# A change to a kernel

A Trainium2 kernel in raw Bass. Each change is traced through the code before it is run; then its result is given, and at the end why.

## The inputs

From the reference program:

~~~python
kernel_name = 'mk_seq_preln_d1_jaxref_r2_b5c8cb'
~~~

The reference program's inputs, by name, type and shape:

~~~text
L0_attn_x: float32 [4, 2048, 512]
L0_attn_conv_w: float32 [512, 1, 4]
L0_attn_conv_b: float32 [512]
L0_attn_Win: float32 [512, 80]
L0_attn_b_in: float32 [80]
L0_attn_Wout: float32 [16, 512]
L0_attn_b_out: float32 [512]
L0_attn_A_log: float32 [16]
L0_ffn_w_router: float32 [512, 64]
L0_ffn_b_router: float32 [64]
L0_ffn_we_gate: float32 [64, 512, 256]
L0_ffn_we_up: float32 [64, 512, 256]
L0_ffn_we_down: float32 [64, 256, 512]
L0_ffn_ws_gate: float32 [512, 256]
L0_ffn_ws_up: float32 [512, 256]
L0_ffn_ws_down: float32 [256, 512]
~~~

## The kernel

This version passes the check below. Parts that the changes do not touch are left out, as marked.

~~~python
from contextlib import ExitStack
import concourse.bass as bass
from concourse import mybir
ALU = mybir.AluOpType
ACT = mybir.ActivationFunctionType
AX = mybir.AxisListType
F32 = mybir.dt.float32
F32R = mybir.dt.float32r
BF16 = mybir.dt.bfloat16
I32 = mybir.dt.int32
U32 = mybir.dt.uint32
P = 128
B, L, D = 4, 2048, 512
T = B * L
DC = D // P
N_STATE, TAPS = 16, 4
PROJ = 3 * N_STATE
E, F, TOPK = 64, 256, 8
FC = F // P
# ... lines 20 to 24 left out
ROW = D + E
NB = T // P
TILES = T * TOPK // P + E
TABLE = (TILES // P + 1) * P
SUB = 4
WSLOTS = 4
UNROLL, SHORT = 8, 4
# ... lines 32 to 34 left out
def after(eng, sem, count):
    if not isinstance(count, int) or count > 0:
# ... lines 37 to 42 left out
def constants(nc, k):
    with ExitStack() as ctx:
        ahead_i = ctx.enter_context(nc.sbuf_tensor("ahead_i", [NB, NB], I32))
        ahead = ctx.enter_context(nc.sbuf_tensor("ahead", [NB, NB], F32))
# ... lines 47 to 61 left out
        def _(pool):
            nc.gpsimd.memset(k.bias_raw[:], 0.0).then_inc(cleared, 1)
            nc.gpsimd.memset(k.ident[:], 0.0).then_inc(cleared, 1)
            nc.gpsimd.memset(k.tri[:], 1.0).then_inc(cleared, 1)
            nc.gpsimd.memset(k.neg_tri[:], -1.0).then_inc(cleared, 1)
# ... lines 67 to 78 left out
            for tri in (k.tri, k.neg_tri):
                nc.gpsimd.affine_select(out=tri[:], in_=tri[:], compare_op=ALU.is_ge, fill=0.0,
                                        base=0, pattern=[[1, P]], channel_multiplier=-1).then_inc(made, 1)
        @block.vector
        def _(dve):
# ... lines 84 to 87 left out
            nc.vector.tensor_scalar(ahead[:], ahead_i[:], 0.0, None, ALU.max)
# ... lines 89 to 96 left out
            nc.vector.tensor_copy(k.ahead[:], ahead[:])
            nc.vector.tensor_scalar(k.is_ahead[:], ahead[:], 1.0, None, ALU.min)
# ... lines 99 to 110 left out
        def _(sp):
# ... lines 112 to 121 left out
            sp.dma_start(k.out[T:T + P, :], k.zeros[:, 0:D]).then_inc(k.zeros_stored, 16)
def ssm_inputs(nc, k):
    QT = 4
    QL = L // QT
    HB = 64
    with ExitStack() as ctx:
        def sb(name, shape, dt=F32):
            return ctx.enter_context(nc.sbuf_tensor(name, shape, dt))
        def ps(name, shape, dt=F32):
            return ctx.enter_context(nc.psum_tensor(name, shape, dt))
        def sem(name):
            return ctx.enter_context(nc.semaphore("a_" + name))
        x_in = sb("a_x", [P, SUB, D])
# ... lines 135 to 138 left out
        xn = sb("a_xn", [P, SUB, D])
# ... lines 140 to 149 left out
        turned = [ps(f"a_turned{i}", [P, DC, P]) for i in range(4)]
        product = [ps(f"a_product{i}", [P, QL]) for i in range(2)]
        bias_ps = ps("a_bias_ps", [P, 1])
# ... lines 153 to 173 left out
        def _(sp):
# ... lines 175 to 182 left out
            def batch(b):
                for q in range(QT):
                    for s in range(SUB):
                        sp.wait_ge(normed, NT * b + SUB * q + s + 1)
                        sp.dma_start(x_in[:, s, :], k.x_blocks[b, SUB * q + s]).then_inc(x_loaded[s], 16)
# ... lines 188 to 197 left out
        def _(v):
# ... lines 199 to 222 left out
            with v.Fori(0, B * QT) as n:
                for s in range(SUB):
                    v.wait_ge(x_loaded[s], 16 * n + 16)
                    nc.vector.bn_stats(stats[:, s, :], x_in[:, s, :])
# ... lines 227 to 232 left out
                for s in range(SUB):
                    v.wait_ge(turned_done, SUB * n + s + 1)
                    nc.vector.tensor_scalar(xn[:, s, :], x_in[:, s, :], moments[:, s, 0:1], rstd[:, s:s + 1],
                                            ALU.subtract, ALU.mult).then_inc(normed, 1)
        @block.tensor
        def _(pe):
# ... lines 239 to 241 left out
            for c in range(DC):
                last = nc.tensor.matmul(bias_ps[0:PROJ, :], win48[:, c, :], conv_b[:, c:c + 1],
                                        start=(c == 0), stop=(c == DC - 1))
            last.then_inc(bias_summed, 1)
            def turn(b, q):
                for s in range(SUB):
# ... lines 248 to 250 left out
                    for c in range(DC):
                        last = nc.tensor.transpose(turned[s][:, c, :], xn[:, s, c * P:(c + 1) * P], k.ident[:])
                    last.then_inc(turned_done, 1)
            def project(b, q):
                pe.wait_ge(xnT_ready, NT * b + min(SUB * (q + 1) + 1, NT) + SUB)
                pe.wait_ge(proj_ready, QT * b + q + 1)
                for pair in range(2):
                    for c in range(DC):
                        at = QL * q + 2 * pair
                        last = nc.tensor.matmul(product[q % 2][:], wtap[:, pair, c, :], xnT[:, c, at:at + QL],
                                                start=(pair == 0 and c == 0), stop=(pair == 1 and c == DC - 1))
                last.then_inc(product_done, 1)
# ... lines 263 to 269 left out
        def _(act):
            for j, w in enumerate((k.ws_gate, k.ws_up)):
                act.dma_start(k.w_gu[:, j, :, :], w.rearrange("(p c) f -> p c f", c=DC)).then_inc(k.shared_loaded, 16)
            act.dma_start(k.w_down[:], k.ws_down.rearrange("(p c) d -> p c d", c=FC)).then_inc(k.shared_loaded, 16)
# ... lines 274 to 292 left out
            def batch(b):
# ... lines 294 to 299 left out
                nc.scalar.copy(proj[0:PROJ, L - 1:L], b48[:]).then_inc(last_set, 1)
# ... lines 301 to 306 left out
def scan_states(nc, k):
    R = B * N_STATE
    H = L // 2
    with ExitStack() as ctx:
        def sb(name, shape, dt=F32):
            return ctx.enter_context(nc.sbuf_tensor("s_" + name, shape, dt))
        def sem(name):
            return ctx.enter_context(nc.semaphore("s_" + name))
# ... lines 315 to 378 left out
        def _(act):
            act.wait_ge(k.shared_loaded, 16 * 4)
            nc.scalar.copy(k.w_gu_high[:], k.w_gu[:]).then_inc(w_high_ready, 1)
            nc.scalar.copy(k.w_down_high[:], k.w_down[:]).then_inc(w_high_ready, 1)
            act.wait_ge(k.wout_loaded, 16 * (4 * B + 1))
            nc.scalar.copy(k.wout_high[:], k.wout_raw[:]).then_inc(w_high_ready, 1)
            nc.scalar.copy(k.wout_low[R:P], k.bias_raw[R:P]).then_inc(w_high_ready, 1)
# ... lines 386 to 396 left out
            for late in range(2):
                act.wait_ge(states_made, late + 1)
                for copy in range(2):
                    nc.scalar.copy(k.states[0:R, copy, H * late:H * late + H],
# ... lines 401 to 466 left out
def token_tiles(nc, k):
    G = L // P
    with ExitStack() as ctx:
        def sb(name, shape, dt=F32):
            return ctx.enter_context(nc.sbuf_tensor("t_" + name, shape, dt))
        def ps(name, shape, dt=F32):
            return ctx.enter_context(nc.psum_tensor("t_" + name, shape, dt))
        def sem(name):
            return ctx.enter_context(nc.semaphore("t_" + name))
        x_in = sb("x_in", [P, SUB, D])
        chs = sb("chs", [P, 2, 2, P], F32R)
        x1 = sb("x1", [P, 2, SUB, D])
# ... lines 479 to 483 left out
        xn = sb("xn", [P, 2, SUB, D])
# ... lines 485 to 490 left out
        hT_high = sb("hT_high", [P, 2, FC, P], F32R)
        hT_low = sb("hT_low", [P, 2, FC, P], F32R)
        y_out = sb("y_out", [P, SUB, D])
        scores = sb("scores", [P, 2, SUB, E])
        biased = sb("biased", [P, SUB, E])
        hi4 = sb("hi4", [P, SUB, GROUPS, 4])
        lo4 = sb("lo4", [P, SUB, GROUPS, 4])
        hi2 = sb("hi2", [P, SUB, GROUPS, 2])
        mid2 = sb("mid2", [P, SUB, GROUPS, 2])
        lo2 = sb("lo2", [P, SUB, GROUPS, 2])
        hi1 = sb("hi1", [P, SUB, GROUPS])
        mid1 = sb("mid1", [P, SUB, GROUPS])
        lo1 = sb("lo1", [P, SUB, GROUPS])
        gscore = sb("gscore", [P, SUB, GROUPS])
        gsorted = sb("gsorted", [P, SUB, GROUPS])
        g_above = sb("g_above", [P, SUB, GROUPS])
        g_tied = sb("g_tied", [P, SUB, GROUPS])
        n_above = sb("n_above", [P, SUB])
        ones8 = sb("ones8", [P, GROUPS])
        g_rank = sb("g_rank", [P, SUB, GROUPS])
        g_open = sb("g_open", [P, SUB, GROUPS])
        masked = sb("masked", [P, SUB, E])
        top = sb("top", [P, SUB, TOPK])
        struck = sb("struck", [P, SUB, E])
        chosen = sb("chosen", [P, 2, SUB, E], BF16)
        picked = sb("picked", [P, SUB, E])
        partial = sb("partial", [P, SUB, E // 2])
        total = sb("total", [P, SUB])
# ... lines 519 to 532 stand in the diff
        x1_made = sem("x1_made")
        var_ready = sem("var_ready")
        rstd_ready = sem("rstd_ready")
        shift_ready = sem("shift_ready")
        normed = sem("normed")
        xn_stored = [sem(f"xn_stored{i}") for i in range(2)]
        xt_done = sem("xt_done")
        xT_ready = sem("xT_ready")
        xT_high_ready = sem("xT_high_ready")
        xT_low_ready = sem("xT_low_ready")
        r_done = sem("r_done")
        scored = sem("scored")
        gu_done = sem("gu_done")
        sig_ready = sem("sig_ready")
        h_made = sem("h_made")
        ht_done = sem("ht_done")
        hT_high_ready = sem("hT_high_ready")
        hT_low_ready = sem("hT_low_ready")
        o_done = sem("o_done")
        out_made = sem("out_made")
        out_stored = [sem(f"out_stored{i}") for i in range(SUB)]
        chosen_ready = sem("chosen_ready")
        weights_ready = sem("weights_ready")
        weights_stored = sem("weights_stored")
        counted = sem("counted")
        counts_kept = sem("counts_kept")
        counts_stored = [sem(f"counts_stored{i}") for i in range(2)]
        ranks_loaded = sem("ranks_loaded")
        block = ctx.enter_context(nc.Block())
        rows = k.rows[0:T, :].rearrange("(b j p) d -> b j p d", j=G, p=P)
        out = k.out[0:T, :].rearrange("(b j p) d -> b j p d", j=G, p=P)
        def walk(eng, step):
            def pair(n, first, last):
                for half in range(2):
                    g = 2 * n + half
                    behind = half if first else 2
                    ahead = 1 - half if last else 2
                    for s in range(SUB):
                        step(g, half, s, behind, ahead)
            pair(0, True, False)
            pair(1, False, False)
            with eng.Fori(2, G // 2 - 1) as n:
                pair(n, False, False)
            pair(G // 2 - 1, False, True)
        @block.sync
        def _(sp):
            def load_x(g, s):
                sp.wait_ge(x1_made, SUB * g + s + 1)
                sp.dma_start(x_in[:, s, :], k.x_blocks[s, g]).then_inc(x_loaded[s], 16)
            def store_xn(g, half, s):
                sp.wait_ge(normed, SUB * g + s + 1)
                sp.dma_start(rows[s, g, :, 0:D], xn[:, half, s, :]).then_inc(xn_stored[half], 16)
            def store_weights(g):
                sp.wait_ge(weights_ready, g + 1)
                for s in range(SUB):
                    sp.dma_start(rows[s, g, :, D:ROW], weights[:, s, :]).then_inc(weights_stored, 16)
            def store_counts(g, half):
                sp.wait_ge(counts_kept, g + 1)
                sp.dma_start(k.counts[bass.ds(SUB * g, SUB)].rearrange("s e t -> e s t"), counts[:, half]) \
                    .then_inc(counts_stored[half], 16)
            def load_ranks(at, to):
                sp.dma_start(k.ranks[at:to, :, 0:P], k.counts[at:to]).then_inc(ranks_loaded, 16)
# ... lines 595 to 597 left out
            def step(g, half, s, behind, ahead):
                if ahead >= 2:
                    load_x(g + 2, s)
                if ahead >= 1 and s >= 2:
# ... lines 602 to 617 left out
            for s in (SUB - 2, SUB - 1):
                store_out(G - 1, s)
            for half in range(2):
                sp.wait_ge(counts_stored[half], 16 * (G // 2 - 1))
            load_ranks(0, SUB * (G - 2))
            for half, g in enumerate((G - 2, G - 1)):
                store_counts(g, half)
            for half in range(2):
                sp.wait_ge(counts_stored[half], 16 * G // 2)
            load_ranks(SUB * (G - 2), NB)
            for g in (G - 2, G - 1):
                store_weights(g)
            for s in range(SUB):
                sp.wait_ge(out_stored[s], 16 * G)
            for half in range(2):
                sp.wait_ge(xn_stored[half], 16 * SUB * G // 2)
            sp.wait_ge(weights_stored, 16 * SUB * G)
            sp.wait_ge(ranks_loaded, 32)
        @block.gpsimd
        def _(pool):
# ... lines 638 to 641 left out
            def weigh(g, half):
                pool.wait_ge(chosen_ready, g + 1)
                after(pool, weights_ready, g)
                nc.gpsimd.tensor_tensor(picked[:], scores[:, half], chosen[:, half], ALU.mult)
# ... lines 646 to 654 left out
                nc.gpsimd.tensor_scalar(total[:], partial[:, :, 0], 1e-20, 1.0 / ROUTED_SCALE, ALU.add, ALU.mult)
                pool.drain()
                nc.gpsimd.tensor_tensor(total[:], total[:], inverse[:], ALU.pow)
                pool.drain()
                after(pool, weights_stored, 16 * SUB * g)
                nc.gpsimd.tensor_tensor(weights[:], picked[:], total[:].unsqueeze(2).to_broadcast([P, SUB, E]),
                                        ALU.mult).then_inc(weights_ready, 1)
            def step(g, half, s, behind, ahead):
                if s == 1 and ahead >= 1:
                    deviation(g + 1)
                if s == SUB - 1 and behind >= 1:
                    weigh(g - 1, 1 - half)
            nc.gpsimd.memset(inverse[:], -1.0)
            pool.drain()
            deviation(0)
            walk(pool, step)
            weigh(G - 1, 1)
        @block.tensor
        def _(pe):
            pe.sem_inc(xt_done, 2 * SUB)
            pe.sem_inc(gu_done, 2)
            pe.sem_inc(ht_done, 2)
            pe.sem_inc(o_done, 2)
            def ssm_out(g, half, s):
                if s == 0:
                    pe.wait_ge(chs_ready, g + 1)
# ... lines 681 to 688 stand in the diff
                                 stop=True).then_inc(y_done, 1)
            def turn_x(g, half, s):
                i = SUB * g + s
                pe.wait_ge(normed, i + 1)
                pe.wait_ge(xT_low_ready, i + 1)
                chunks = xn[:, half, s, :].rearrange("p (q c) -> p c q", c=DC)
                for c in range(DC):
                    last = nc.tensor.transpose(ps_x[:, c, :], chunks[:, c, :], k.ident[:])
                last.then_inc(xt_done, 1)
            def gate_up(g, s, turned):
                i = SUB * g + s
                pe.wait_ge(xT_high_ready, i + 2)
                pe.wait_ge(h_made, i + 1)
                for j, (x, w) in enumerate(((xT_high, k.w_gu_high), (xT_high, k.w_gu_low), (xT_low, k.w_gu_high))):
                    if x is xT_low:
                        if turned:
                            turn_h(*turned)
                        pe.wait_ge(xT_low_ready, i + 2)
                    for c in range(DC):
                        last = nc.tensor.matmul(ps_gu[s % 2][:], x[:, s % 2, c, :], w[:, :, c, :],
                                                start=(j == 0 and c == 0), stop=(j == 2 and c == DC - 1))
                last.then_inc(gu_done, 1)
            def route(g, s):
                i = SUB * g + s
                pe.wait_ge(xT_ready, i + 2)
                pe.wait_ge(scored, i + 1)
                for c in range(DC):
                    last = nc.tensor.matmul(ps_r[:, s, :], xT[:, s % 2, c, :],
                                            k.w_r[:, c, :], start=(c == 0), stop=(c == DC - 1))
                last.then_inc(r_done, 1)
            def down(g, s):
                i = SUB * g + s
                pe.wait_ge(hT_high_ready, i + 2)
                pe.wait_ge(out_made, i + 1)
                for j, (x, w) in enumerate(((hT_high, k.w_down_high), (hT_high, k.w_down_low), (hT_low, k.w_down_high))):
                    if x is hT_low:
                        pe.wait_ge(hT_low_ready, i + 2)
                    for c in range(FC):
                        last = nc.tensor.matmul(ps_o[:], x[:, s % 2, c, :], w[:, c, :],
                                                start=(j == 0 and c == 0), stop=(j == 2 and c == FC - 1))
                last.then_inc(o_done, 1)
            def turn_h(g, s):
                i = SUB * g + s
                pe.wait_ge(h_made, i + 3)
                pe.wait_ge(hT_low_ready, i + 1)
                chunks = h[:, s % 2, :].rearrange("p (q c) -> p c q", c=FC)
                for c in range(FC):
                    last = nc.tensor.transpose(ps_h[:, c, :], chunks[:, c, :], k.ident[:])
                last.then_inc(ht_done, 1)
            def count(g, half):
                pe.wait_ge(chosen_ready, g + 1)
                after(pe, counts_kept, g)
                for s in range(SUB):
                    if s > 0:
                        previous = chosen[:, half, s - 1, :]
                    elif not isinstance(g, int) or g > 0:
# ... lines 745 to 754 stand in the diff
                    ssm_out(g + 1, 1 - half, 2 * s)
                if s < SUB - 1:
                    after_this = (g, half, s + 1)
                elif ahead >= 1:
                    after_this = (g + 1, 1 - half, 0)
                else:
                    after_this = None
                if after_this:
                    turn_x(*after_this)
                if s < 2 and ahead >= 1:
                    ssm_out(g + 1, 1 - half, 2 * s + 1)
                if s > 0:
                    previous = (g, s - 1)
                elif behind >= 1:
                    previous = (g - 1, SUB - 1)
                else:
                    previous = None
                gate_up(g, s, previous)
                if after_this:
                    route(after_this[0], after_this[2])
                if previous:
                    down(*previous)
                if s == SUB - 1 and behind >= 1:
                    count(g - 1, 1 - half)
            for s in range(SUB):
                ssm_out(0, 0, s)
# ... lines 781 to 783 left out
            turn_h(G - 1, SUB - 1)
            down(G - 1, SUB - 1)
            count(G - 1, 1)
        @block.scalar
        def _(act):
# ... lines 789 to 791 left out
            act.sem_inc(hT_high_ready, 1)
            def copy_states(g, half):
                after(act, y_done, SUB * (g - 1))
                nc.scalar.copy(chs[:, half], k.states[:, :, bass.ds(P * g, P)].bitcast(F32)).then_inc(chs_ready, 1)
            def normalize(g, half, s):
                if s == 0:
                    act.wait_ge(shift_ready, g + 1)
                    after(act, xn_stored[half], 8 * SUB * (g - half))
                act.wait_ge(xt_done, SUB * g + s + 1)
                nc.scalar.activation(xn[:, half, s, :], x1[:, half, s, :], ACT.Identity, bias=shift[:, s:s + 1],
                                     scale=rstd[:, s:s + 1]).then_inc(normed, 1)
            def keep_x(g, s):
                i = SUB * g + s
                act.wait_ge(xt_done, i + 1 + 2 * SUB)
                act.wait_ge(gu_done, i + 1)
                nc.scalar.copy(xT[:, s % 2], ps_x[:]).then_inc(xT_ready, 1)
                nc.scalar.copy(xT_high[:, s % 2], ps_x[:]).then_inc(xT_high_ready, 1)
            def sigmoid(g, s):
                i = SUB * g + s
                act.wait_ge(gu_done, i + 3)
                act.wait_ge(h_made, i + 1)
                nc.scalar.activation(sig[:, s % 2, :], ps_gu[s % 2][:, 0, :], ACT.Sigmoid).then_inc(sig_ready, 1)
            def score(g, half, s):
                i = SUB * g + s
                act.wait_ge(r_done, i + 1)
                if s == 0:
                    after(act, weights_ready, g - 1)
                nc.scalar.activation(scores[:, half, s, :], ps_r[:, s, :], ACT.Sigmoid).then_inc(scored, 1)
            def keep_h(g, s):
# ... lines 821 to 839 stand in the diff
                    keep_x(g + 1, 0)
                if s > 0:
                    keep_h(g, s - 1)
                elif behind >= 1:
                    keep_h(g - 1, SUB - 1)
                sigmoid(g, s)
                if s < SUB - 1:
# ... lines 847 to 852 stand in the diff
                normalize(0, 0, s)
            keep_x(0, 0)
            for s in range(2, SUB):
                normalize(0, 0, s)
            score(0, 0, 0)
            walk(act, step)
            keep_h(G - 1, SUB - 1)
            for half in range(2):
                keep_counts(G - 2 + half, half)
        @block.vector
        def _(v):
            v.sem_inc(x1_made, SUB)
            v.sem_inc(h_made, 2)
            v.sem_inc(out_made, 1)
            v.sem_inc(xT_low_ready, 1)
            v.sem_inc(hT_low_ready, 1)
            nc.vector.memset(ones8[:], 1.0)
# ... lines 870 to 877 stand in the diff
                    nc.vector.bn_stats(stats[:, s, :], x1[:, half, s, :])
            def variance():
                v.drain()
                for s in range(SUB):
                    nc.vector.bn_aggr(moments[:, s, :], stats[:, s, :])
                v.drain()
                nc.vector.tensor_scalar(var_eps[:], moments[:, :, 1], LN_EPS, None, ALU.add).then_inc(var_ready, 1)
            def shifts(g):
                v.wait_ge(rstd_ready, g + 1)
                nc.vector.scalar_tensor_tensor(out=shift[:], in0=moments[:, :, 0], scalar=-1.0, in1=rstd[:],
                                               op0=ALU.mult, op1=ALU.mult).then_inc(shift_ready, 1)
            def keep_low(g, s):
                i = SUB * g + s
                v.wait_ge(xT_high_ready, i + 2)
                v.wait_ge(gu_done, i + 1)
                nc.vector.tensor_tensor(xT_low[:, s % 2], ps_x[:], xT_high[:, s % 2].bitcast(F32),
                                        ALU.subtract).then_inc(xT_low_ready, 1)
            def keep_h_low(g, s):
# ... lines 896 to 902 stand in the diff
                v.wait_ge(sig_ready, i + 1)
                nc.vector.tensor_tensor(silu[:, s % 2, :], sig[:, s % 2, :], ps_gu[s % 2][:, 0, :], ALU.mult)
                v.drain()
                v.wait_ge(ht_done, i + 1)
                nc.vector.tensor_tensor(h[:, s % 2, :], silu[:, s % 2, :], ps_gu[s % 2][:, 1, :],
                                        ALU.mult).then_inc(h_made, 1)
            def finish(g, half, s):
                i = SUB * g + s
                v.wait_ge(o_done, i + 3)
                after(v, out_stored[s], 16 * g)
                nc.vector.tensor_tensor(y_out[:, s, :], x1[:, half, s, :], ps_o[:], ALU.add).then_inc(out_made, 1)
            def group_scores(g, half):
                v.wait_ge(scored, SUB * (g + 1) + SUB)
                nc.vector.tensor_tensor(biased[:], scores[:, half], k.router_bias[:].unsqueeze(1).to_broadcast(
                    [P, SUB, E]), ALU.add)
                v.drain()
                b4 = biased[:].rearrange("p s (g e) -> p (s g) e", e=GSIZE)
                flat = lambda a: a[:].rearrange("p s g e -> p (s g) e")
                nc.vector.tensor_tensor(flat(hi4), b4[:, :, 0:4], b4[:, :, 4:8], ALU.max)
                nc.vector.tensor_tensor(flat(lo4), b4[:, :, 0:4], b4[:, :, 4:8], ALU.min)
                v.drain()
                nc.vector.tensor_tensor(flat(hi2), flat(hi4)[:, :, 0:2], flat(hi4)[:, :, 2:4], ALU.max)
                nc.vector.tensor_tensor(flat(mid2), flat(hi4)[:, :, 0:2], flat(hi4)[:, :, 2:4], ALU.min)
                nc.vector.tensor_tensor(flat(lo2), flat(lo4)[:, :, 0:2], flat(lo4)[:, :, 2:4], ALU.max)
                v.drain()
                nc.vector.tensor_tensor(flat(lo2), flat(lo2), flat(mid2), ALU.max)
                nc.vector.tensor_tensor(hi1[:], hi2[:, :, :, 0], hi2[:, :, :, 1], ALU.max)
                nc.vector.tensor_tensor(mid1[:], hi2[:, :, :, 0], hi2[:, :, :, 1], ALU.min)
                v.drain()
                nc.vector.tensor_tensor(lo1[:], lo2[:, :, :, 0], lo2[:, :, :, 1], ALU.max)
                v.drain()
                nc.vector.tensor_tensor(lo1[:], lo1[:], mid1[:], ALU.max)
                v.drain()
                nc.vector.tensor_tensor(gscore[:], hi1[:], lo1[:], ALU.add)
            def open_groups():
                v.drain()
                for s in range(SUB):
                    nc.vector.max(gsorted[:, s, :], gscore[:, s, :])
                v.drain()
                fourth = gsorted[:, :, TOP_GROUPS - 1:TOP_GROUPS].to_broadcast([P, SUB, GROUPS])
                nc.vector.tensor_tensor(g_above[:], gscore[:], fourth, ALU.is_gt)
                nc.vector.tensor_tensor(g_tied[:], gscore[:], fourth, ALU.is_equal)
                v.drain()
                nc.vector.tensor_reduce(n_above[:], g_above[:], AX.X, ALU.add)
                v.drain()
                for s in range(SUB):
                    nc.vector.tensor_tensor_scan(g_rank[:, s, :], ones8[:], g_tied[:, s, :], n_above[:, s:s + 1],
                                                 ALU.mult, ALU.add)
                v.drain()
                nc.vector.scalar_tensor_tensor(out=g_tied[:], in0=g_rank[:], scalar=float(TOP_GROUPS), in1=g_tied[:],
                                               op0=ALU.is_le, op1=ALU.mult)
                v.drain()
                nc.vector.tensor_tensor(g_open[:], g_above[:], g_tied[:], ALU.add)
            def choose(g, half):
                v.drain()
                nc.vector.tensor_tensor(
                    masked[:].rearrange("p s (g e) -> p (s g) e", e=GSIZE),
                    biased[:].rearrange("p s (g e) -> p (s g) e", e=GSIZE),
                    g_open[:].rearrange("p s g -> p (s g)").unsqueeze(2).to_broadcast([P, SUB * GROUPS, GSIZE]),
                    ALU.mult)
                v.drain()
                for s in range(SUB):
                    nc.vector.max(top[:, s, :], masked[:, s, :])
                v.drain()
                for s in range(SUB):
                    nc.vector.match_replace(struck[:, s, :], top[:, s, :], masked[:, s, :], NEG)
                v.drain()
                after(v, counted, g)
                after(v, weights_ready, g - 1)
                nc.vector.tensor_tensor(chosen[:, half], struck[:], masked[:], ALU.not_equal).then_inc(chosen_ready, 1)
            def step(g, half, s, behind, ahead):
                if s < 2 and ahead >= 1:
                    residual(g + 1, 1 - half, 2 * s)
                if s >= 2:
                    finish(g, half, s - 2)
                elif behind >= 1:
                    finish(g - 1, 1 - half, s + 2)
                if s == 1 and behind >= 1:
                    v.drain()
                if s < 2 and ahead >= 1:
                    residual(g + 1, 1 - half, 2 * s + 1)
# ... lines 984 to 991 stand in the diff
                    keep_low(g + 1, 0)
                if s > 0:
                    keep_h_low(g, s - 1)
# ... lines 995 to 1000 stand in the diff
                    elif s == 1:
                        open_groups()
                    elif s == 2:
                        choose(g - 1, 1 - half)
            for s in range(SUB):
                residual(0, 0, s)
            spread(0, 0, range(SUB))
            variance()
            shifts(0)
            keep_low(0, 0)
            walk(v, step)
            group_scores(G - 1, 1)
            keep_h_low(G - 1, SUB - 1)
            open_groups()
            finish(G - 1, 1, SUB - 2)
            choose(G - 1, 1)
            finish(G - 1, 1, SUB - 1)
def tile_table(nc, k):
    Q = TILES // P + 1
    with ExitStack() as ctx:
        def sb(name, shape, dt=F32):
            return ctx.enter_context(nc.sbuf_tensor("q_" + name, shape, dt))
        ones = sb("ones", [P, E])
        begun_i = sb("begun_i", [P, E], I32)
        tiles = sb("tiles", [P, E])
        used = sb("used", [P, E])
        upto = sb("upto", [P, E])
        last = sb("last", [P, 1])
        this = sb("this", [P, Q])
        before = sb("before", [P, Q])
        expert = sb("expert", [P, Q])
        order = sb("order", [P, Q])
        order_before = sb("order_before", [P, Q])
        first = sb("first", [P, Q])
        order_i = sb("order_i", [P, Q], I32)
        place_i = sb("place_i", [P, Q], I32)
        place = sb("place", [P, Q])
        new = sb("new", [P, Q])
        scrap = sb("scrap", [P, 5 * Q, E])
        alive = sb("alive", [P, Q])
        start = sb("start", [P, Q])
# ... lines 1042 to 1052 left out
        def ps(name, shape):
            return ctx.enter_context(nc.psum_tensor("q_" + name, shape, F32))
        ps_total = ps("ps_total", [P, E])
        ps_base = ps("ps_base", [E, NB])
        ps_step = ps("ps_step", [NB, E])
        ps_turned = ps("ps_turned", [E, 2, P])
        ps_begin = [ps(f"ps_begin{i}", [NB, 512]) for i in range(2)]
        ps_first = [ps(f"ps_first{i}", [P, 512]) for i in range(2)]
# ... lines 1061 to 1070 left out
        def _(v):
# ... lines 1072 to 1083 left out
            nc.vector.tensor_scalar(last[:], upto[:, E - 1:E], -1.0, None, ALU.add)
            nc.vector.tensor_scalar(before[:], k.tile_f[:], -1.0, None, ALU.add)
            v.drain()
            nc.vector.tensor_scalar(this[:], k.tile_f[:], last[:], None, ALU.min)
            nc.vector.tensor_scalar(before[:], before[:], last[:], None, ALU.min)
            nc.vector.tensor_scalar(alive[:], k.tile_f[:], last[:], None, ALU.is_le)
            nc.vector.tensor_scalar(this_row[:], k.tile_row[0:E, :], last[0:E, :], None, ALU.min)
# ... lines 1091 to 1144 left out
        def _(pe):
            totals = k.ranks[:, :, P - 1]
            nc.tensor.matmul(ps_total[:], k.left[:], totals, start=True, stop=True).then_inc(totalled, 1)
            nc.tensor.matmul(ps_base[:], totals, k.ahead[:], start=True, stop=True).then_inc(totalled, 1)
# ... lines 1149 to 1166 left out
def expert_tiles(nc, k):
# ... lines 1168 to 1171 left out
    with ExitStack() as ctx:
        def sb(name, shape, dt=F32):
            return ctx.enter_context(nc.sbuf_tensor("e_" + name, shape, dt))
        def ps(name, shape, dt=F32):
            return ctx.enter_context(nc.psum_tensor("e_" + name, shape, dt))
        def sem(name):
            return ctx.enter_context(nc.semaphore("e_" + name))
        W = 2 * DC * F + FC * D
# ... lines 1180 to 1191 left out
        hT_high = sb("hT_high", [P, 2, FC, P], F32R)
        hT_low = sb("hT_low", [P, 2, FC, P], F32R)
        y = sb("y", [P, YS, D])
# ... lines 1195 to 1199 left out
        ps_x = ps("ps_x", [P, DC, P])
        ps_gu = [ps(f"ps_gu{i}", [P, 2, F]) for i in range(2)]
        ps_h = ps("ps_h", [P, FC, P])
        ps_find = [ps(f"ps_find{i}", [P, 2, P + 2]) for i in range(2)]
        ps_y = [ps(f"ps_y{i}", [P, D]) for i in range(2)]
# ... lines 1205 to 1227 left out
        hT_high_ready = sem("hT_high_ready")
# ... lines 1229 to 1240 left out
        def short_walk(eng, step):
            for i in range(UNROLL):
                step(i, i % SHORT, lambda ahead, i=i: (i + ahead) % UNROLL)
            with eng.Fori(UNROLL // SHORT, (TILES - UNROLL) // SHORT) as n:
                even = eng.snap((n & 1) * SHORT, min_val=0, max_val=SHORT)
                odd = eng.snap(SHORT - even, min_val=0, max_val=SHORT)
                for s in range(SHORT):
                    step(SHORT * n + s, s,
                         lambda ahead, s=s: ((even, odd)[(s + ahead) // SHORT % 2] + (s + ahead) % SHORT))
            for i in range(TILES - UNROLL, TILES):
                step(i, i % SHORT, lambda ahead, i=i: (i + ahead) % UNROLL)
        def exists(i):
            return not isinstance(i, int) or 0 <= i < TILES
# ... lines 1254 to 1330 left out
        def _(pe):
            words = Words(pe)
            def turn_x(i, s):
                pe.wait_ge(gathered[s % XS], 16 // XS * (i - s % XS) + 16)
                after(pe, xT_low_ready, i)
                chunks = x[:, s % XS, 0:D].rearrange("p (q c) -> p c q", c=DC)
                for c in range(DC):
                    last = nc.tensor.transpose(ps_x[:, c, :], chunks[:, c, :], k.ident[:])
                last.then_inc(xt_done, 1)
            def expert_of(i):
                return pe.snap(entry(pe, i, 0, 2 * WSLOTS * E - 1) // (2 * WSLOTS), min_val=0, max_val=E - 1)
            def find(i, experts):
                pe.wait_ge(marked, i + SHORT)
                after(pe, picked, i)
                for t, e in enumerate(experts):
                    last = nc.tensor.matmul(ps_find[t // 2][:, t % 2, :], past[:, t, :],
                                            k.ranks[:, bass.ds(e, 1), :].rearrange("j o t -> j (o t)"), start=True,
                                            stop=True)
                    if t % 2 == 1:
                        last.then_inc(found, 2)
            def gate_up(i, s):
# ... lines 1352 to 1358 left out
                for x, w in ((xT_high, high), (xT_high, low), (xT_low, high)):
                    if x is xT_low:
                        pe.wait_ge(xT_low_ready, i + 1)
                    for c in range(DC):
                        last = nc.tensor.matmul(ps_gu[s % 2][:], x[:, s % 2, c, :], w[:, c], start=(n == 0),
# ... lines 1364 to 1367 left out
                last.then_inc(gu_done, 1)
            def down(i, s):
                place = words.place(s)
                high, low = (w[:, bass.ds(place, 1), DOWN:W].rearrange("p o (c d) -> p c (o d)", c=FC)
                             for w in (w_high, w_low))
                pe.wait_ge(w_low_ready[1], i + 2)
                pe.wait_ge(hT_high_ready, i + 1)
                after(pe, y_made, i - 1)
                n = 0
                for x, w in ((hT_high, high), (hT_high, low), (hT_low, high)):
                    if x is hT_low:
                        pe.wait_ge(hT_low_ready, i + 1)
                    for c in range(FC):
                        last = nc.tensor.matmul(ps_y[s % 2][:], x[:, s % 2, c, :], w[:, c], start=(n == 0),
                                                stop=(n == 3 * FC - 1))
                        n += 1
                last.then_inc(y_done, 1)
            def turn_h(i, s):
                pe.wait_ge(h_made, i + 1)
                after(pe, hT_low_ready, i)
                chunks = h[:, s % 2, :].rearrange("p (q c) -> p c q", c=FC)
                for c in range(FC):
                    last = nc.tensor.transpose(ps_h[:, c, :], chunks[:, c, :], k.ident[:])
                last.then_inc(ht_done, 1)
# ... lines 1392 to 1423 left out
        def _(act):
            words = Words(act)
            def split_high(i, s, part):
# ... lines 1427 to 1432 left out
                split_weights(act, words, s, lambda half, place: nc.scalar.copy(
                    w_high[:, bass.ds(place, 1), PARTS[part]], w_raw[:, bass.ds(half, 1), PARTS[part]]))
                act.drain().then_inc(w_high_ready[part], 1)
            def keep_x(i, s, slot):
# ... lines 1437 to 1439 left out
                nc.scalar.copy(xT_high[:, s % 2], ps_x[:]).then_inc(xT_high_ready, 1)
                after(act, retired, i - YS + 2)
                nc.scalar.copy(y_ids[:, bass.ds(slot, 1)], tile_ids[:, bass.ds(i, 1)])
                after(act, y_made, i - SHORT + 1)
                nc.scalar.copy(weight[:, s % SHORT:s % SHORT + 1],
                               x[:, bass.ds(slot, 1), bass.ds(e + D, 1)].rearrange("p o d -> p (o d)")) \
                    .then_inc(weight_ready, 1)
            def activate(i, s):
                act.wait_ge(gu_done, i + 1)
                after(act, h_made, i - 1)
                nc.scalar.activation(silu[:, s % 2, :], ps_gu[s % 2][:, 0, :], ACT.Silu).then_inc(silu_ready, 1)
            def keep_h(i, s):
                act.wait_ge(ht_done, i + 1)
                after(act, y_done, i - 1)
                nc.scalar.copy(hT_high[:, s % 2], ps_h[:]).then_inc(hT_high_ready, 1)
            def take_ids(i, column):
                act.wait_ge(picked, i + 1)
                nc.scalar.copy(x_ids[:, bass.ds(column, 1)], tile_ids[:, bass.ds(i, 1)]).then_inc(ids_ready, 1)
# ... lines 1458 to 1482 left out
        def _(v):
# ... lines 1484 to 1496 left out
            def keep_h_low(i, s):
                v.wait_ge(hT_high_ready, i + 1)
                after(v, y_done, i - 1)
                nc.vector.tensor_tensor(hT_low[:, s % 2], ps_h[:], hT_high[:, s % 2].bitcast(F32),
                                        ALU.subtract).then_inc(hT_low_ready, 1)
            def hidden(i, s):
                v.wait_ge(silu_ready, i + 1)
                after(v, ht_done, i - 1)
                nc.vector.tensor_tensor(h[:, s % 2, :], silu[:, s % 2, :], ps_gu[s % 2][:, 1, :],
                                        ALU.mult).then_inc(h_made, 1)
            def scale(i, s, slot):
# ... lines 1508 to 1510 left out
                nc.vector.tensor_scalar(y[:, bass.ds(slot, 1), :].rearrange("p o d -> p (o d)"), ps_y[s % 2][:],
# ... lines 1512 to 1561 left out
def program(nc, x, conv_w, conv_b, Win, b_in, Wout, b_out, A_log, w_router, b_router,
            we_gate, we_up, we_down, ws_gate, ws_up, ws_down, out):
    with ExitStack() as ctx:
        def sb(name, shape, dt=F32):
            return ctx.enter_context(nc.sbuf_tensor(name, shape, dt))
# ... lines 1567 to 1586 left out
        k.counts = nc.dram_tensor("rank_counts", [NB, E, P], BF16).ap()
# ... lines 1588 to 1595 left out
        with ExitStack() as early:
            def sb(name, shape, dt=F32):
                return early.enter_context(nc.sbuf_tensor(name, shape, dt))
            k.tri = sb("tri", [P, P], BF16)
            k.neg_tri = sb("neg_tri", [P, P], BF16)
            k.ahead = sb("ahead_bf", [NB, NB], BF16)
# ... lines 1602 to 1610 left out
            k.wout_high = sb("wout_high", [P, B, D], F32R)
            k.wout_low = sb("wout_low", [P, B, D], F32R)
# ... lines 1613 to 1615 left out
            k.w_down_high = sb("w_down_high", [P, FC, D], F32R)
            k.w_down_low = sb("w_down_low", [P, FC, D], F32R)
# ... lines 1618 to 1621 left out
            with ExitStack() as raw:
                k.zeros, k.wout_raw, k.bias_raw, k.w_gu, k.w_down = (
                    raw.enter_context(nc.sbuf_tensor(name, shape, F32)) for name, shape in
                    (("zeros", [P, ROW]), ("wout_raw", [P, B, D]), ("bias_raw", [P, B, D]),
                     ("w_gu", [P, 2, DC, F]), ("w_down", [P, FC, D])))
# ... lines 1627 to 1635 left out
def kernel(**inputs):
# ... lines 1637 to 1645 left out
    args.append(nc.dram_tensor("out_0", (T + P, D), F32, kind="ExternalOutput").ap())
    program(nc, *args)
    result = run_bass_kernel_spmd(nc, [arrays], core_ids=[0])
    return result.results[0]["out_0"][:T].reshape(B, L, D)
~~~

## The check

Each version is built for the chip and then run in the instruction-level simulator with its race detector on. The run must end, and the outputs must be finite and agree with the reference within bounds. A version can fail by a data race, a semaphore race, a deadlock, NaN or inf, wrong values, a read of memory that it has not written, or a refusal by the build. The simulator fills memory that was never written with NaN and refuses most reads of bytes that still belong to an earlier tile. The race detector takes semaphore waits and drains, with what follows from them, as order. Queue order serves between TensorE's matmuls and transposes, except in the row-tile case below; on another engine it does not order a compute instruction's write after an earlier compute instruction's read, whatever the distance. It also counts as data races, when nothing orders them, two engines on one PSUM bank and 32-partition quadrant, reads included; two matmuls from different row tiles of one tiling mode into one bank and quadrant; and two Pool instructions in which different Q7 cores both read or both write the same 16 partitions, the cores being counted from each operand's start partition. A wait on an engine's compute instruction covers its earlier compute instructions. Most reads of SBUF or PSUM bytes last written under another tensor's name are refused, padding included.

## Change 1, to the kernel above

~~~diff
--- before.py
+++ after.py
@@ -519,14 +519,16 @@
         inverse = sb("inverse", [P, SUB])
         weights = sb("weights", [P, SUB, E])
         counts = sb("counts", [E, 2, SUB, P], BF16)
-        ps_y = ps("ps_y", [P, D])
+        ps_y = [ps(f"ps_y{i}", [P, D]) for i in range(2)]
         ps_x = ps("ps_x", [P, DC, P])
-        ps_r = ps("ps_r", [P, SUB, E])
-        ps_h = ps("ps_h", [P, FC, P])
+        ps_rh = ps("ps_rh", [P, SUB * E + FC * P])
+        ps_r = ps_rh[:, 0:SUB * E].rearrange("p (s e) -> p s e", s=SUB)
+        ps_h = ps_rh[:, SUB * E:].rearrange("p (c t) -> p c t", c=FC)
         ps_gu = [ps(f"ps_gu{i}", [P, 2, F]) for i in range(2)]
         ps_o = ps("ps_o", [P, D])
-        ps_count = ps("ps_count", [E, SUB, P])
-        first_y = (ps_y[:], ps_o[:], ps_gu[0][:].rearrange("p j f -> p (j f)"), ps_gu[1][:].rearrange("p j f -> p (j f)"))
+        ps_count = ps("ps_count", [P, SUB * P])
+        counted_at = ps_count[0:E].rearrange("e (s t) -> e s t", s=SUB)
+        first_y = (ps_y[0], ps_y[1], ps_o, ps_count)
         x_loaded = [sem(f"x_loaded{i}") for i in range(SUB)]
         chs_ready = sem("chs_ready")
         y_done = sem("y_done")
@@ -681,8 +683,8 @@
                 if isinstance(g, int) and g == 0:
                     bank = first_y[s]
                 else:
-                    bank = ps_y
-                    pe.wait_ge(x1_made, SUB * g + s + SUB)
+                    bank = ps_y[s % 2]
+                    pe.wait_ge(x1_made, SUB * g + s + SUB - 1)
                 nc.tensor.matmul(bank[:], chs[:, half, 0, :], k.wout_high[:, s, :], start=True,
                                  stop=False)
                 nc.tensor.matmul(bank[:], chs[:, half, 1, :], k.wout_low[:, s, :], start=False,
@@ -745,10 +747,10 @@
                         previous = chosen[:, 1 - half, SUB - 1, :]
                     else:
                         previous = None
-                    last = nc.tensor.matmul(ps_count[:, s, :], chosen[:, half, s, :], k.tri[:], start=True,
+                    last = nc.tensor.matmul(counted_at[:, s, :], chosen[:, half, s, :], k.tri[:], start=True,
                                             stop=previous is None)
                     if previous is not None:
-                        last = nc.tensor.matmul(ps_count[:, s, :], previous, k.neg_tri[:], start=False, stop=True)
+                        last = nc.tensor.matmul(counted_at[:, s, :], previous, k.neg_tri[:], start=False, stop=True)
                 last.then_inc(counted, 1)
             def step(g, half, s, behind, ahead):
                 if s < 2 and ahead >= 1:
@@ -821,19 +823,16 @@
                 i = SUB * g + s
                 act.wait_ge(ht_done, i + 3)
                 act.wait_ge(o_done, i + 1)
-                nc.scalar.copy(hT_high[:, s % 2], ps_h[:]).then_inc(hT_high_ready, 1)
+                nc.scalar.copy(hT_high[:, s % 2], ps_h).then_inc(hT_high_ready, 1)
             def keep_counts(g, half):
                 act.wait_ge(counted, g + 1)
                 after(act, counts_stored[half], 8 * (g - half))
-                nc.scalar.copy(counts[:, half], ps_count[:]).then_inc(counts_kept, 1)
+                nc.scalar.copy(counts[:, half], counted_at).then_inc(counts_kept, 1)
             def step(g, half, s, behind, ahead):
                 if s == 1 and behind >= 2:
                     keep_counts(g - 2, half)
                 if s == 1 and ahead >= 2:
                     copy_states(g + 2, half)
-                if s >= 2 and ahead >= 1:
-                    for t in (2 * s - 4, 2 * s - 3):
-                        normalize(g + 1, 1 - half, t)
                 if s < SUB - 1:
                     keep_x(g, s + 1)
                 elif ahead >= 1:
@@ -847,6 +846,9 @@
                     score(g, half, s + 1)
                 elif ahead >= 1:
                     score(g + 1, 1 - half, 0)
+                if s in (1, 2) and ahead >= 1:
+                    for t in (2 * s - 2, 2 * s - 1):
+                        normalize(g + 1, 1 - half, t)
             for g in range(2):
                 copy_states(g, g)
             for s in range(2):
@@ -870,8 +872,8 @@
             def residual(g, half, s):
                 v.wait_ge(y_done, SUB * g + s + 1)
                 v.wait_ge(x_loaded[s], 16 * g + 16)
-                bank = first_y[s] if isinstance(g, int) and g == 0 else ps_y[:]
-                nc.vector.tensor_tensor(x1[:, half, s, :], x_in[:, s, :], bank, ALU.add).then_inc(x1_made, 1)
+                bank = first_y[s] if isinstance(g, int) and g == 0 else ps_y[s % 2]
+                nc.vector.tensor_tensor(x1[:, half, s, :], x_in[:, s, :], bank[:], ALU.add).then_inc(x1_made, 1)
             def spread(g, half, tiles):
                 v.drain()
                 for s in tiles:
@@ -896,7 +898,7 @@
                 i = SUB * g + s
                 v.wait_ge(hT_high_ready, i + 2)
                 v.wait_ge(o_done, i + 1)
-                nc.vector.tensor_tensor(hT_low[:, s % 2], ps_h[:], hT_high[:, s % 2].bitcast(F32),
+                nc.vector.tensor_tensor(hT_low[:, s % 2], ps_h, hT_high[:, s % 2].bitcast(F32),
                                         ALU.subtract).then_inc(hT_low_ready, 1)
             def hidden(g, s):
                 i = SUB * g + s
@@ -984,8 +986,6 @@
                     spread(g + 1, 1 - half, (2 * s, 2 * s + 1))
                 if s == 1 and ahead >= 1:
                     variance()
-                if s == 2 and ahead >= 1:
-                    shifts(g + 1)
                 if s < SUB - 1:
                     keep_low(g, s + 1)
                 elif ahead >= 1:
@@ -995,6 +995,8 @@
                 elif behind >= 1:
                     keep_h_low(g - 1, SUB - 1)
                 hidden(g, s)
+                if s == 1 and ahead >= 1:
+                    shifts(g + 1)
                 if behind >= 1:
                     if s == 0:
                         group_scores(g - 1, 1 - half)
~~~

### Trace

1. The hunks in order.
 - Banks: `ps_y` becomes two tensors. `ps_r` and `ps_h` become two views of one tensor `ps_rh`. `ps_count` grows to 128 partitions with the view `counted_at` on its first 64. `first_y` becomes (`ps_y[0]`, `ps_y[1]`, `ps_o`, `ps_count`).
 - `ssm_out`: the bank is `ps_y[s % 2]`, and the `x1_made` wait is looser by one.
 - `count`: writes through `counted_at`.
 - `keep_h`, `keep_counts`: read the views without `[:]`.
 - ScalarE `step`: `normalize(g + 1, ...)` moves from the front of s = 2, 3 to the end of s = 1, 2.
 - `residual`: reads the alternating bank. `keep_h_low`: reads the view.
 - VectorE `step`: `shifts(g + 1)` moves from s = 2 to s = 1, after `hidden`.

2. Space and shape. `ps_rh` has SUB*E + FC*P = 256 + 256 = 512 fp32 per partition, exactly one 2 KiB bank. Banks after: 2 (`ps_y`) + 1 (`ps_x`) + 1 (`ps_rh`) + 2 (`ps_gu`) + 1 (`ps_o`) + 1 (`ps_count`) = 8. The eight banks of the chip suffice. `ps_r[:, s, :]` is [128, 64], `ps_h[:, c, :]` is [128, 128] and `counted_at[:, s, :]` is [64, 128], as before. Each `first_y` entry is 512 columns on 128 partitions. Shapes close.

3. Does the looser `x1_made` wait let TensorE overwrite an unread `ps_y` bank? VectorE starts with `v.sem_inc(x1_made, SUB)`, so residual of tile m leaves m + 5. Tile j waits j + 3, which is residual j - 2. Tile 4 waits 7, residual 2, and reuses the bank of tile 0. Tile 5 waits 8, residual 3, and reuses that of tile 1. Tile 63 waits 66, residual 61, its own bank. Order holds.

4. Do the new `first_y` banks clash with later users? `count(0)` waits `chosen_ready` 1, from VectorE long after residual(3). `down(0)` waits `hT_high_ready`, which follows `turn_h(0)` and so `h_made` 3; VectorE's hidden(0) comes after all four first residuals. Closed by those waits.

5. Does moving `shifts` and `normalize` break a count or overwrite `shift` too early? VectorE at (g,1) runs variance, then hidden(g,1), then shifts(g+1) with `rstd_ready` g+2, which Pool gives in `deviation(g + 1)` at its s = 1. ScalarE at (g,1) runs sigmoid(g,1) before `normalize`, so hidden(g,1) gets its input. The last of the older readers of `shift`, normalize(g, 2) and (g, 3), stand in ScalarE step (g-1, 2) (for g = 0 before the walk). hidden(g,1) waits `sig_ready` of a later ScalarE instruction, so the overwrite is ordered after them. For `rstd`, variance(g+1) follows hidden(g,0), whose `sig_ready` wait also covers those readers; Pool waits on it, as far as `var_ready` stands in the left-out body of `deviation`. `normed` still counts tiles in order. No cycle shows.

6. The shared bank `ps_rh`: who touches it? With tile i, step i holds:
 - TensorE: `turn_x(i+1)`, two passes of `gate_up(i)`, `turn_h(i-1)` (writes `ps_h`), the third pass, `route(i+1)` (writes `ps_r`), `down(i-1)`.
 - ScalarE: `keep_x(i+1)`, `keep_h(i-1)` (reads `ps_h`), `sigmoid(i)`, `score(i+1)` (reads `ps_r`).
 - VectorE: `keep_low(i+1)`, `keep_h_low(i-1)` (reads `ps_h`), `hidden(i)`.
 All are on 128 partitions, so every quadrant is shared. The Trainium skill's PSUM page says a different address in the same bank and quadrant still collides, and that two reads by different engines collide too. Disjoint columns therefore do not help.

7. Is `route(i+1)` ordered against `keep_h(i-1)`? Take i = 1: `route` of tile 2 against `keep_h` of tile 0.
 - `keep_h(0)` waits `ht_done` 3; TensorE starts it at 2, so `turn_h(0)` gives it. It also waits `o_done` 1, already met by the initial 2. It may then start while TensorE goes on to the third pass.
 - `route` of tile 2 waits `xT_ready` 4 and `scored` 3. Initial values of these stand in left-out lines 789 to 791. `xT_ready` can at most demand `keep_x(2)`: `keep_x(3)` needs a turn that TensorE issues later, so a stricter meaning would stall the kernel. `keep_x(2)` stands in ScalarE step 1 before `keep_h(0)`.
 - `scored`: the last `group_scores(15, 1)` waits 4*16 + 4 = 68, while only 64 scores are made, so it starts at 4 or more. The wait for 3 is then met at once.
 - Between `turn_h(0)` and `route` of tile 2, TensorE's only other wait is `xT_low_ready` 3, which is `keep_low(1)` on VectorE in step 0, before `keep_h_low(0)`.
 Hence nothing makes `route` of tile 2 wait for `keep_h(0)`. In the other direction, `keep_h(0)` waits only for `turn_h(0)`, issued before that route. Neither orders the other: a TensorE write and a ScalarE read in one bank and quadrant.

8. Does VectorE have the same exposure? `keep_h_low(0)` waits `hT_high_ready` 2, that is `keep_h(0)`, and `o_done` 1. `route` of tile 2 has no wait on `hT_low_ready`; the first TensorE wait for it is in `down(0)`, after the route. Unordered as well. Further, `score` of tile 2 waits only `r_done`, so it may read `ps_r` on ScalarE while `keep_h_low(0)` reads `ps_h` on VectorE: two reads on one bank, also counted.

9. Is `turn_h(i-1)` ordered after `score(i)`? For i = 1, `turn_h(0)` waits `h_made` 3 (hidden of tile 0, which follows sigmoid(0)) and `hT_low_ready` 1. ScalarE step 0 runs sigmoid(0) and then score(1). `gate_up(1)` waits `xT_high_ready` 3, which is keep_x(1), also before score(1). No wait covers score(1), so `turn_h(0)` may write the bank while score(1) reads it.

10. Was this pair protected earlier by separate tensors? Before, `ps_r` was a tensor of 256 columns and `ps_h` another; on a shared bank the waits needed did not exist, because the two had eight allocations in eight banks. For `ps_r` alone, `route(i+1)` against `score(i)` is ordered by the `xT_ready` wait of `keep_x(i+1)`, which follows `score(i)`. That same wait falls just short of `keep_h(i-1)`.

11. Do the accumulate bits suffer? `route` runs its four matmuls without another TensorE instruction in between, and `turn_h` accumulates nothing. TensorE executes matmuls in program order, so `start=True` clearing the bank harms no open group. Values would be right without collisions.

12. Weighing. The alternating `ps_y` banks, the new first banks and the earlier `shifts`/`normalize` all close. The merged `ps_rh` does not: from step 1 of the first pair on, route, `turn_h`, `keep_h`, `keep_h_low` and `score` touch one bank from three engines with no order between several pairs. This is met in every step and rests on absent waits, not on chance timing. No build refusal or stall comes before it. The forecast is a data race reported as a PSUM bank conflict.

Verdict before the run: it fails with a data race (chance of passing: 4 in 100).

### Result

The version failed with a data race.

~~~text
PsumBankConflict: PSUM bank conflict (core 0): PE WRITE(t_ps_rh) and the earlier Activation READ(t_ps_rh) both use PSUM bank 3, partitions 0-31, and nothing orders them: the earlier instruction is Activation instruction #138 and engine PE is only synchronized with Activation instructions through #137.
Prior Instruction I-3320 : ACT Activation wait:S[t_r_done]>=2 out=[dt.float32@t_scores_set+64:[[512, 128], [1, 64]]] in=[dt.float32@t_ps_rh_set+64:[[512, 128], [1, 64]], 0, 1, 0] func=ActivationFunctionType.Sigmoid  update:S[t_scored]++1
Current Instruction I-1843 :  PE Matmult wait:S[t_hT_low_ready]>=1 out=[dt.float32@t_ps_rh_set+256:[[512, 128], [1, 128]]] in=[dt.float32@ident_set:[[128, 128], [1, 128]], dt.float32@t_h_set:[[512, 128], [2, 128]]] start_tensor_calc=True stop_tensor_calc=True is_transpose=True tile_size=(128, 128) tile_position=(0, 0) 
~~~

## Trying a fix

Step 9 found this pair: the PE write waiting `t_hT_low_ready` >= 1 is `turn_h(0, 0)`, and the Activation read waiting `t_r_done` >= 2 (#138) is `score` of tile 1. PE is synchronized only through #137. Steps 7 and 8 name the other unordered pairs, mended too.

~~~diff
--- before.py
+++ after.py
@@ -705,4 +705,5 @@
                     if x is xT_low:
                         if turned:
+                            pe.wait_ge(scored, i + SUB + 1)
                             turn_h(*turned)
                         pe.wait_ge(xT_low_ready, i + 2)
@@ -715,4 +716,5 @@
                 pe.wait_ge(xT_ready, i + 2)
                 pe.wait_ge(scored, i + 1)
+                after(pe, hT_low_ready, i)
                 for c in range(DC):
                     last = nc.tensor.matmul(ps_r[:, s, :], xT[:, s % 2, c, :],
~~~

With `scored` likely starting at 4, i + SUB + 1 is `score` of tile i, so `turn_h` follows that read. `hT_low_ready` starts at 1, so count i in `route` is `keep_h_low` of tile i - 2, after its `keep_h`; `score` then follows both. Neither awaited instruction needs later TensorE work, and tile 63 asks for 68, the last count. The main risk is a left-out start value or a hidden second race. Chance of passing: 88 in 100.

The patched version passed the check.

The pass bears out the two added waits: together they order the pairs of steps 7 to 9 on `ps_rh`, so the patch cures the fault. Neither wait was tested alone, and the patched version was not run on a chip. `turn_h` now waits for a score, and `route` for `keep_h_low`. The merged bank stays. The start count of 4 for `scored` rests on left-out lines.

## Why change 1 failed

The deciding rule is in the message and the Trainium skill's PSUM page: two engines on one bank and quadrant need order, whatever the columns. Before the change `ps_r` and `ps_h` were separate tensors in separate banks, and that alone protected these lines.

A chip would be harmed when the two overlap: the page measured TensorE-write with ScalarE-read raising `PSUM_COLLISION` and colliding readers mostly getting wrong data.

The trace in hindsight. Step 9 decided it: it names the reported pair.

Step 8 is false in "the first TensorE wait for it is in `down(0)`": `turn_h(0, 0)` already waits `hT_low_ready` 1, met by the initial `v.sem_inc(hT_low_ready, 1)`. The first wait that needs `keep_h_low(0)` is that of `down(0)`, for 2, so its finding stands. Step 10 is wrong in "the two had eight allocations": the eight are all the PSUM tensors of `token_tiles`, of which `ps_r` and `ps_h` are two.

The pairs of steps 7 and 8 (`route` with `keep_h` and `keep_h_low`, `score` with `keep_h_low`) were not reported; the patched version orders them as well. Steps 7 and 9 lean on start counts in left-out lines. The patched version keeps the alternating `ps_y`, the new first banks and the early `shifts` and `normalize`, and it ran to the end, so the pass agrees with steps 3 to 5 without testing those hunks alone.

To carry over. When two PSUM tensors are merged into one bank, list every TensorE write and every ScalarE or VectorE access of both halves, and require that waits, directly or through other instructions, order each pair on different engines that meets in a 32-partition quadrant, even for disjoint columns.
